# A change to a kernel

A Trainium2 kernel in raw Bass. Each change is traced through the code before it is run; then its result is given, and at the end why.

## The inputs

The reference program's inputs, by name, type and shape:

~~~text
x: float32 [2, 64, 64, 256]
L0_conv_Wq: float32 [256, 256]
L0_conv_Wk: float32 [256, 256]
L0_conv_Wv1: float32 [256, 256]
L0_conv_Wv2: float32 [256, 256]
L0_conv_Wo: float32 [256, 256]
L0_conv_ln_agg_g: float32 [256]
L0_conv_ln_agg_b: float32 [256]
L0_conv_W1: float32 [256, 512]
L0_conv_b1: float32 [512]
L0_conv_W2: float32 [512, 256]
L0_conv_b2: float32 [256]
L0_conv_ln_out_g: float32 [256]
L0_conv_ln_out_b: float32 [256]
L1_conv_mh_in_w: float32 [1160, 256]
L1_conv_mh_conv_w: float32 [640, 1, 4]
L1_conv_mh_conv_b: float32 [640]
L1_conv_mh_dt_bias: float32 [8]
L1_conv_mh_A_log: float32 [8]
L1_conv_mh_D: float32 [8]
L1_conv_mh_norm_w: float32 [512]
L1_conv_mh_out_w: float32 [256, 512]
L1_conv_mv_in_w: float32 [1160, 256]
L1_conv_mv_conv_w: float32 [640, 1, 4]
L1_conv_mv_conv_b: float32 [640]
L1_conv_mv_dt_bias: float32 [8]
L1_conv_mv_A_log: float32 [8]
L1_conv_mv_D: float32 [8]
L1_conv_mv_norm_w: float32 [512]
L1_conv_mv_out_w: float32 [256, 512]
L1_conv_fc_w: float32 [256, 1024]
L1_conv_fc_b: float32 [256]
~~~

## The kernel

This version passes the check below. Parts that the changes do not touch are left out, as marked.

~~~python
from contextlib import ExitStack
import concourse.bass as bass
from concourse import mybir
F32 = mybir.dt.float32
F32R = mybir.dt.float32r
ALU = mybir.AluOpType
ACT = mybir.ActivationFunctionType
AX_X = mybir.AxisListType.X
P = 128
BANK = 512
B, N, E = 2, 64, 256
H = 8
DK = E // H
PAIRS = H // 2
TOK = B * N * N
KT = E // P
# ... lines 17 to 20 left out
SPLIT = (("hi", "hi"), ("lo", "hi"), ("hi", "lo"))
# ... lines 22 to 32 left out
L = 64
CHUNK = 512
TT = CHUNK // P
SEQS = CHUNK // L
NCHUNK = TOK // CHUNK
A_LOG_MAX = 80.0
def need(eng, sem, value):
    if isinstance(value, int) and value <= 0:
        return
    eng.wait_ge(sem, value)
def need_apart(eng, passed, *waits):
    for sem, value in waits:
        need(eng, sem, value)
    eng.sem_inc(passed, 1)
class Tools:
    def __init__(self, nc, ctx, tag):
        self.nc, self.ctx, self.tag = nc, ctx, tag
    def sb(self, name, shape, dt=F32):
        return self.ctx.enter_context(self.nc.sbuf_tensor(f"{self.tag}_{name}", shape, dt))
    def banks(self, n=8):
        return [self.ctx.enter_context(self.nc.psum_tensor(f"{self.tag}_bank{i}", [P, BANK], F32)) for i in range(n)]
    def sem(self, name):
        return self.nc.alloc_semaphore(name=f"{self.tag}_{name}")
class Chain:
    def __init__(self, eng, sem, base=0):
        self.eng, self.sem, self.base, self.n = eng, sem, base, 0
    def mark(self, ins):
        self.n += 1
        ins.then_inc(self.sem, 1)
    def value(self):
        return self.base + self.n
    def wait(self):
        self.eng.wait_ge(self.sem, self.value())
    def link(self, ins):
        self.mark(ins)
        self.wait()
def make_identity(pool, ident, sem):
    pool.memset(ident[:, :], 0.0).then_inc(sem, 1)
# ... lines 71 to 218 stand in the diff
    DD = 22
    M = 32
    LB = 4
    NG = N // LB
    KL = 8
    JB = 4
# ... lines 225 to 230 stand in the diff
        bank = t_.banks(NB)
        X_ = [ctx.enter_context(nc.psum_tensor(f"att_x{u}", [P, BANK], F32)) for u in range(2)]
# ... lines 233 to 253 stand in the diff
        o_copied, o_stored = sem("o_copied"), [sem(f"o_stored{u}") for u in range(2)]
# ... lines 255 to 266 stand in the diff
        NORM_AT = {m + 1: k for m, k in INVERT_AT.items()}
        TURN_AT = {m + 1 + h: 2 * k + h for m, k in NORM_AT.items() for h in range(2)}
# ... lines 269 to 274 stand in the diff
                    sp.dma_start(q[b * 64:(b + 1) * 64, :],
                                 qk_dram[n * 64:(n + 1) * 64, b * N * N:(b + 1) * N * N]).then_inc(q_loaded, 16)
            def load_k(n, c):
                need(sp, scored, n * NG + (c - 1) * (KL // LB))
                for b in range(B):
                    for h2 in range(2):
# ... lines 281 to 287 stand in the diff
                    sp.dma_start(v2in[h2 * N:(h2 + 1) * N, :, :], v2_dram[c // 2, c % 2, h2]).then_inc(v2_loaded, 16)
            def load_v1(c, half):
                for h2 in range(2):
                    sp.dma_start(v1[half][h2 * N:(h2 + 1) * N, :, :],
                                 v1_dram[c // 2, c % 2, h2][:, half * (N // 2):(half + 1) * (N // 2)])\
                        .then_inc(v1_loaded[half], 16)
            def store(c, e):
                pr, b = c // 2, c % 2
                sp.wait_ge(o_copied, c * N + (e + 1) * EB)
                rows = out_dram[pr * 2 * DK:(pr + 1) * 2 * DK, b * N * N + e * EB * N:b * N * N + (e + 1) * EB * N]
# ... lines 298 to 327 stand in the diff
                        load_k(n + 1, 1)
            for u in range(2):
# ... lines 330 to 339 stand in the diff
                              v2.unsqueeze(1).broadcast_to((P, 2, d1 - d0, N)), ALU.mult).then_inc(ready, 1)
        @block.gpsimd
        def _(pool):
            for u in range(2):
                pool.memset(kb[u][:, :, :, :], 0.0).then_inc(kb_zeroed, 1)
            make_identity(pool, ident, ident_set)
            for u in range(2):
                pool.memset(w[u][:, :, :, :], 0.0).then_inc(w_zeroed, 1)
            def norm(n, k):
                pool.wait_ge(inverted, n * NK + k + 1)
# ... lines 350 to 357 stand in the diff
                if n < PAIRS and m in NORM_AT:
                    norm(n, NORM_AT[m])
        @block.vector
        def _(dve):
            def least_of(n, k):
                if k == 0:
                    dve.wait_ge(s_copied, (n + 1) * NG)
# ... lines 365 to 384 stand in the diff
                if n < PAIRS and m in LEAST_AT:
                    least_of(n, LEAST_AT[m])
                if n < PAIRS and m in INVERT_AT:
                    invert(n, INVERT_AT[m])
        @block.tensor
        def _(pe):
            pe.wait_ge(ident_set, 2)
            qv = q[:, :].rearrange("p (i l) -> p l i", l=N)
            def scores(n, g):
                c = g * LB // KL
                if g == 0:
# ... lines 396 to 416 stand in the diff
                mm.then_inc(turned, 1)
            def row(c, i):
                r = c * N + i
                if i % WB == 0:
                    pe.wait_ge(w_built, (c * 8 + i // WB + 1) * 2)
                need(pe, o_copied, r - NB + 1)
                for s in range(STRIPS):
                    if i % 2 == 0 and s == 0:
                        pe.wait_ge(av_by_dve, r // 2 + 1)
                    if i % 2 == 0 and s == DD // STRIP_D:
                        pe.wait_ge(av_by_pool, r // 2 + 1)
# ... lines 428 to 439 stand in the diff
                    scores(n, m)
                if n < PAIRS and m in TURN_AT:
                    turn(n, TURN_AT[m])
        @block.scalar
        def _(act):
            act.wait_ge(w_zeroed, 2)
            def copy_scores(n, g):
                if g == 0:
                    need(act, turned, n * (N // JB))
                act.wait_ge(scored, n * NG + g + 1)
                act.activation(raw[:, :, :, g * LB:(g + 1) * LB].rearrange("p j h l -> p l h j"),
                               X_[g % 2][:, :].rearrange("p (l h j) -> p l h j", l=LB, h=2), ACT.Copy, scale=-SCALE)\
                    .then_inc(s_copied, 1)
            def exps(n, j0, j1):
                for j in range(j0, j1):
# ... lines 455 to 462 stand in the diff
                act.wait_ge(turned, n * (N // JB) + g + 1)
                act.activation(att[n % 2][:, :, g * JB:(g + 1) * JB].rearrange("p m j -> p j m"),
                               X_[g % 2][:, :].rearrange("p (j m) -> p j m", j=JB), ACT.Copy).then_inc(t_copied, 1)
# ... lines 466 to 477 stand in the diff
                if k % 4 == 0:
                    act.wait_ge(v1_loaded[half], c * 32 + 32)
                need(act, i_done, (c * 8 + k - 1) * WB)
                for h2 in range(2):
                    r = slice(h2 * N, (h2 + 1) * N)
                    act.activation(w[k % 2][r, :, :, h2 * 16:h2 * 16 + STRIP_D],
                                   v1[half][r, (k % 4) * WB:(k % 4 + 1) * WB, :]
                                   .rearrange("p i (s d) -> p i s d", s=STRIPS), ACT.Copy).then_inc(w_built, 1)
            def evict(c, i):
                e = i // EB
                if i % EB == 0:
                    need(act, o_stored[e % 2], (c * (N // EB // 2) + e // 2) * 16 * STRIP_D)
                act.wait_ge(i_done, c * N + i + 1)
                act.activation(ev[e % 2][:, i % EB, :], bank[(c * N + i) % NB][:, :], ACT.Copy).then_inc(o_copied, 1)
                if i % WB == 1 and i // WB < 7:
# ... lines 493 to 507 stand in the diff
                    copy_scores(n, m)
                if n < PAIRS and m in TURN_AT:
                    copy_att(n, TURN_AT[m])
                if n < PAIRS:
                    exps(n, *EXPS[m])
class Carried:
    def __init__(self, nc, ctx):
        t_ = Tools(nc, ctx, "dt")
# ... lines 516 to 518 left out
        self.raw = [t_.sb(f"raw{d}", [P, n, NH]) for d in range(2)]
        self.dt = [t_.sb(f"dt{d}", [P, n, NH]) for d in range(2)]
        self.step = {s: t_.sb("dt_" + s, [P, n, NH]) for s in ("x", "e", "u", "d", "lnu", "r")}
# ... lines 522 to 524 left out
def block_mlp(nc, x, attn_dram, W, x1, mamba, carried):
    with ExitStack() as ctx:
        t_ = Tools(nc, ctx, "mlp")
        sb, sem = t_.sb, t_.sem
        bank = t_.banks()
# ... lines 530 to 532 left out
        ident = sb("ident", [P, P])
# ... lines 534 to 537 left out
        att = [sb(f"att{u}", [P, KT, CHUNK]) for u in range(2)]
        xin = [sb(f"xin{u}", [P, TT, E]) for u in range(2)]
# ... lines 540 to 551 left out
        raw, dt, step_, dtb, nega = carried.raw, carried.dt, carried.step, carried.dtb, carried.nega
        ident_set, w_loaded, eps_set = sem("ident_set"), sem("w_loaded"), sem("eps_set")
# ... lines 554 to 575 left out
        block = ctx.enter_context(nc.Block())
        @block.sync
        def _(sp):
            def load(c, u):
                if c >= NCHUNK:
                    return
                need(sp, added, 2 * c - 2)
                sp.dma_start(att[u][:, :, :], attv[:, :, c * CHUNK:(c + 1) * CHUNK]).then_inc(in_loaded[u], 16)
                sp.dma_start(xin[u][:, :, :], rows_in[c]).then_inc(in_loaded[u], 16)
            def store(c, u):
                sp.wait_ge(o_ready, c + 1)
                sp.dma_start(rows_out[c], o[u][:, :, :]).then_inc(o_stored[u], 16)
# ... lines 588 to 591 left out
            sp.dma_start(wo[:, :, :], W["Wo"].rearrange("(k p) n -> p k n", p=P)).then_inc(wo_loaded, 16)
            load(0, 0)
            for n, name in (("g1", "ln_agg_g"), ("be1", "ln_agg_b"), ("b2", "b2"), ("g2", "ln_out_g"),
                            ("be2", "ln_out_b")):
                sp.dma_start(row[n][:, :], W[name].partition_broadcast(P)).then_inc(rows_loaded, 16)
            sp.dma_start(b1[:, :], W["b1"]).then_inc(rows_loaded, 16)
            load(1, 1)
            sp.dma_start(w1[:, :, :], W["W1"].rearrange("(k p) n -> p k n", p=P)).then_inc(w_loaded, 16)
# ... lines 600 to 616 left out
        def _(pool):
            pool.memset(eps[:, :], EPS).then_inc(eps_set, 1)
            make_identity(pool, ident, ident_set)
            pool.memset(wdt[:, :, :], 0.0).then_inc(wdt_zeroed, 1)
            for d in range(2):
                pool.wait_ge(win_loaded, 16 * d + 16)
                for k in range(KT):
                    pool.tensor_copy(carried.win_hi[d][:, k], win[:, k]).then_inc(win_split, 1)
                pool.wait_ge(win_split, 2 * KT * d + KT)
                for k in range(KT):
                    pool.tensor_tensor(carried.win_lo[d][:, k], win[:, k], carried.win_hi[d][:, k], ALU.subtract)\
                        .then_inc(win_split, 1)
                pool.wait_ge(win_split, 2 * KT * d + 2 * KT)
        @block.tensor
        def _(pe):
# ... lines 632 to 717 left out
        def _(act):
# ... lines 719 to 787 left out
        def _(dve):
# ... lines 789 to 791 left out
            def layer_norm(n, c, chain, v, out, gain, bias, done):
                for t in range(TT):
                    ins = dve.bn_stats(stats[n][:, t, :], v[:, t, :])
# ... lines 795 to 873 left out
def block_mamba(nc, W2, x1, out, prev, carried, dt_dram):
    with ExitStack() as ctx:
        t_ = Tools(nc, ctx, "mb")
        sb, sem = t_.sb, t_.sem
        bank = t_.banks()
        PR_ = bank[0:3]
# ... lines 880 to 887 left out
        ident = sb("ident", [P, P])
# ... lines 889 to 892 left out
        raw, dtt, step_of_dt, dtb, nega = carried.raw, carried.dt, carried.step, carried.dtb, carried.nega
# ... lines 894 to 896 left out
        bias = sb("bias", [P, E])
        xin = [sb(f"xin{u}", [P, TT, E]) for u in range(2)]
        pv = [sb(f"pv{u}", [P, TT, E]) for u in range(2)]
        ot = [sb(f"ot{u}", [P, TT, E]) for u in range(2)]
        xT_hi, xT_lo = sb("xT_hi", [P, KT, CHUNK], F32R), sb("xT_lo", [P, KT, CHUNK], F32R)
# ... lines 902 to 929 left out
        turned, xT_copied, x_split, proj_done = sem("turned"), sem("xT_copied"), sem("x_split"), sem("proj_done")
# ... lines 931 to 939 left out
        PARTS = [(0, HN, NT, -1), (1, 0, NT, 6)]
        GROUPS = [("x", CT, XB0 + CT * P, 0)]
        for m in range(CT):
            GROUPS += [("x", m, XB0 + m * P, (m + 1) % 2), ("z", m, m * P, 2)]
        NG = len(GROUPS)
# ... lines 945 to 954 left out
        rows = {n: a.rearrange("(c t p) e -> c p t e", t=TT, p=P) for n, a in (("x", x1), ("o", prev))}
        grid = {n: a.rearrange("(b h c t q) e -> b q h c t e", b=B, h=N, t=2, q=2)
                for n, a in (("x", x1), ("o", out), ("p", prev), ("d", dt_dram[2]))}
        block = ctx.enter_context(nc.Block())
# ... lines 959 to 1115 left out
            def turn_x(c):
                pe.wait_ge(x_silued, CT * c + CT)
                for p in range(PAIR):
                    if p == 0:
                        pe.wait_ge(conv_done, GR * c + 4)
                    elif p == 1:
                        pe.wait_ge(z_silued, CT * c + CT)
                        for n, (_, _, _, first) in enumerate(PARTS):
                            if c == first + 7:
                                pe.wait_ge(dAT_ready, n + 1)
                    elif p == 2:
                        pe.wait_ge(conv_done, GR * c + GR)
                    else:
                        pe.wait_ge(xtok_copied, PAIR * c + 1)
                    for m in range(CT):
                        mm = pe.transpose(PR_[XTOK_BANK[p]][:, m * P:(m + 1) * P], xc[c % 2][:, m, p * P:(p + 1) * P],
                                          ident[:, :])
                    mm.then_inc(xtok_done, 1)
# ... lines 1134 to 1213 left out
        def _(act):
# ... lines 1215 to 1253 left out
            def exp_negative(n):
                _, n0, n1, _ = PARTS[n]
# ... lines 1256 to 1258 left out
            def log_and_inverse(n):
                _, n0, n1, _ = PARTS[n]
# ... lines 1261 to 1265 left out
            def decay_of(n):
                _, n0, n1, _ = PARTS[n]
                act.wait_ge(prod_ready, n + 1)
                act.activation(step_of_dt["u"][:, n0:n1, :], step_of_dt["u"][:, n0:n1, :], ACT.Exp).then_inc(dA_ready, 1)
            def copy_dAT(n, b):
                _, n0, n1, _ = PARTS[n]
# ... lines 1272 to 1316 left out
        def _(dve):
# ... lines 1318 to 1329 left out
            def parts_of(n):
                d, n0, n1, _ = PARTS[n]
# ... lines 1332 to 1369 left out
            def tap(c, j, back):
# ... lines 1371 to 1376 left out
                src = PR_[j % 2][:, :].rearrange("p (s t) -> p s t", s=SEQS)[:, :, 0:L - back]
# ... lines 1378 to 1394 left out
            def add_skip(c, half):
# ... lines 1396 to 1398 left out
                for q in range(2):
                    dve.wait_ge(y_done, 4 * c + 2 * half + q + 1)
                    for hp in range(2):
                        m = 2 * half + hp
                        pq = "p (a q t) -> p q a t"
                        ins = dve.scalar_tensor_tensor(
# ... lines 1405 to 1408 left out
                    ins.then_inc(y_read, 1)
# ... lines 1410 to 1414 left out
            def mean_square(c):
                dve.wait_ge(col_done, c + 1)
                dve.tensor_scalar(ms[:, :], PR_[1][:, 0:TT], 1.0 / DI, EPS, ALU.mult, ALU.add).then_inc(col_read, 1)
            def scale_out(c, t):
# ... lines 1419 to 1425 left out
                dve.scalar_tensor_tensor(out=ot[c % 2][:, t, :], in0=YA_[t // 2][:, (t % 2) * E:(t % 2 + 1) * E],
                                         scalar=rstd[:, t:t + 1], in1=pv[c % 2][:, t, :] if way(c) else bias[:, :],
                                         op0=ALU.mult, op1=ALU.add).then_inc(out_read, 1)
# ... lines 1429 to 1488 left out
def build(nc, T, out):
    def scratch(name, shape):
        return nc.dram_tensor(name, shape, F32, kind="Internal").ap()
    qk = scratch("qk_t", (2 * E, TOK))
    v = scratch("v", (TOK, 2 * E))
    mixed = scratch("mixed_t", (E, TOK))
# ... lines 1495 to 1502 stand in the diff
    dt_dram = [scratch(n, shape) for n, shape in (("dA_rows", (TOK * NH,)), ("dA_cols", (TOK * NH,)),
                                                  ("dt_raw", (TOK, NH)))]
    with ExitStack() as ctx:
        carried = Carried(nc, ctx)
        with nc.cleanup_on_exit():
            block_mlp(nc, T["x"], mixed, T, x1, W2, carried)
        block_mamba(nc, W2, x1, out, by_rows, carried, dt_dram)
def kernel(**inputs):
# ... lines 1511 to 1534 left out
    T = {n: nc.dram_tensor("in_" + n, v.shape, mybir.dt.from_np(v.dtype), kind="ExternalInput").ap()
# ... lines 1536 to 1540 left out
~~~

## The check

Each version is built for the chip and then run in the instruction-level simulator with its race detector on. The run must end, and the outputs must be finite and agree with the reference within bounds. A version can fail by a data race, a semaphore race, a deadlock, NaN or inf, wrong values, a read of memory that it has not written, or a refusal by the build. The simulator fills memory that was never written with NaN and refuses most reads of bytes that still belong to an earlier tile.

## Change 1, to the kernel above

~~~diff
--- before.py
+++ after.py
@@ -71,148 +71,7 @@
     pool.wait_ge(sem, 1)
     pool.affine_select(out=ident[:, :], in_=ident[:, :], compare_op=ALU.not_equal, fill=1.0, base=0,
                        pattern=[[-1, P]], channel_multiplier=1).then_inc(sem, 1)
-def block_projections(nc, x, W, qk_dram, v_dram):
-    STEPS = TOK // CHUNK
-    with ExitStack() as ctx:
-        t_ = Tools(nc, ctx, "prj")
-        sb, sem = t_.sb, t_.sem
-        bank = t_.banks()
-        T_, Q_, V_ = bank[0:2], bank[2:6], bank[6:8]
-        ident = sb("ident", [P, P])
-        wqk = sb("wqk", [P, 2, KT, E])
-        wv = sb("wv", [P, KT, 2, E])
-        wqk_ = {n: sb(f"wqk_{n}", [P, 2, KT, E], F32R) for n in ("hi", "lo")}
-        wv_ = {n: sb(f"wv_{n}", [P, KT, 2 * E], F32R) for n in ("hi", "lo")}
-        xin = [sb(f"xin{u}", [P, TT, E]) for u in range(2)]
-        xT = {n: [sb(f"xT{u}_{n}", [P, KT, CHUNK], F32R) for u in range(2)] for n in ("hi", "lo")}
-        w_split = sem("w_split")
-        qk = [sb(f"qk{u}", [P, 4, CHUNK]) for u in range(2)]
-        vs = [sb(f"vs{u}", [P, TT, 2 * E]) for u in range(2)]
-        ident_set, qk_w_loaded, v_w_loaded = sem("ident_set"), sem("qk_w_loaded"), sem("v_w_loaded")
-        x_loaded = [sem(f"x_loaded{u}") for u in range(2)]
-        transposed, xT_hi_ready, xT_lo_ready = sem("transposed"), sem("xT_hi_ready"), sem("xT_lo_ready")
-        qk_done, qk_by_act, qk_by_dve = sem("qk_done"), sem("qk_by_act"), sem("qk_by_dve")
-        v_done, v_by_act, v_by_dve = sem("v_done"), sem("v_by_act"), sem("v_by_dve")
-        qk_stored = [sem(f"qk_stored{u}") for u in range(2)]
-        v_stored = [sem(f"v_stored{u}") for u in range(2)]
-        block = ctx.enter_context(nc.Block())
-        rows = x.rearrange("(g t p) c -> g p t c", t=TT, p=P)
-        qk_out = qk_dram.rearrange("(m p) t -> p m t", p=P)
-        v_out = v_dram.rearrange("(g t p) c -> g p t c", t=TT, p=P)
-        def stages(eng, step):
-            step(0, 0, False)
-            step(1, 1, False)
-            with eng.Fori(1, STEPS // 2 - 1) as r:
-                step(r * 2, 0, False)
-                step(r * 2 + 1, 1, False)
-            step(STEPS - 2, 0, False)
-            step(STEPS - 1, 1, True)
-        @block.sync
-        def _(sp):
-            def load(t, u):
-                need(sp, transposed, 2 * t - 2)
-                sp.dma_start(xin[u][:, :, :], rows[t]).then_inc(x_loaded[u], 16)
-            load(0, 0)
-            for m, name in enumerate(("Wq", "Wk")):
-                sp.dma_start(wqk[:, m], W[name].rearrange("(k p) n -> p k n", p=P)).then_inc(qk_w_loaded, 16)
-            load(1, 1)
-            for m, name in enumerate(("Wv1", "Wv2")):
-                sp.dma_start(wv[:, :, m], W[name].rearrange("(k p) n -> p k n", p=P)).then_inc(v_w_loaded, 16)
-            with sp.Fori(1, STEPS // 2) as r:
-                load(r * 2, 0)
-                load(r * 2 + 1, 1)
-        @block.gpsimd
-        def _(pool):
-            make_identity(pool, ident, ident_set)
-            def store(t, u, last):
-                pool.wait_ge(qk_by_act, 2 * t + 2)
-                pool.wait_ge(qk_by_dve, 2 * t + 2)
-                pool.dma_start(qk_out[:, :, bass.ds(t * CHUNK, CHUNK)], qk[u][:, :, :]).then_inc(qk_stored[u], 16)
-                pool.wait_ge(v_by_act, 2 * t + 2)
-                pool.wait_ge(v_by_dve, 2 * t + 2)
-                pool.dma_start(v_out[t], vs[u][:, :, :]).then_inc(v_stored[u], 16)
-            stages(pool, store)
-            for u in range(2):
-                pool.wait_ge(qk_stored[u], 16 * STEPS // 2)
-                pool.wait_ge(v_stored[u], 16 * STEPS // 2)
-        TERMS = [(k, xn, wn) for k in range(KT) for xn, wn in SPLIT]
-        @block.tensor
-        def _(pe):
-            def turn(t, u):
-                pe.wait_ge(x_loaded[u], (t // 2) * 16 + 16)
-                need(pe, xT_lo_ready, 2 * t)
-                for k in range(KT):
-                    for tile in range(TT):
-                        mm = pe.transpose(T_[k][:, tile * P:(tile + 1) * P], xin[u][:, tile, k * P:(k + 1) * P],
-                                          ident[:, :])
-                    mm.then_inc(transposed, 1)
-            def step(t, u, last):
-                pe.wait_ge(xT_lo_ready, 2 * t + 2)
-                need(pe, qk_by_act, 2 * t)
-                need(pe, qk_by_dve, 2 * t)
-                for m in range(4):
-                    for i, (k, xn, wn) in enumerate(TERMS):
-                        mm = pe.matmul(Q_[m][:, :], wqk_[wn][:, m // 2, k, (m % 2) * P:(m % 2 + 1) * P],
-                                       xT[xn][u][:, k, :], start=(i == 0), stop=(i == len(TERMS) - 1))
-                    mm.then_inc(qk_done, 1)
-                if not last:
-                    turn(t + 1, 1 - u)
-                if isinstance(t, int) and t == 0:
-                    pe.wait_ge(w_split, 4)
-                for tile in range(TT):
-                    need(pe, (v_by_act, v_by_dve)[tile % 2], 2 * t + tile // 2)
-                    for i, (k, xn, wn) in enumerate(TERMS):
-                        mm = pe.matmul(V_[tile % 2][:, :], xT[xn][u][:, k, tile * P:(tile + 1) * P],
-                                       wv_[wn][:, k, :], start=(i == 0), stop=(i == len(TERMS) - 1))
-                    mm.then_inc(v_done, 1)
-            pe.wait_ge(ident_set, 2)
-            turn(0, 0)
-            pe.wait_ge(w_split, 2)
-            stages(pe, step)
-        def evacuate(eng, copy, mine):
-            by_qk, by_v = ((qk_by_act, v_by_act), (qk_by_dve, v_by_dve))[mine]
-            def copy_xT(t, u):
-                need(eng, v_done, TT * (t - 1))
-                for k in range(KT):
-                    if mine == 0:
-                        eng.wait_ge(transposed, 2 * t + k + 1)
-                        copy(xT["hi"][u][:, k, :], T_[k][:, :]).then_inc(xT_hi_ready, 1)
-                    else:
-                        eng.wait_ge(xT_hi_ready, 2 * t + k + 1)
-                        eng.tensor_tensor(xT["lo"][u][:, k, :], T_[k][:, :], xT["hi"][u][:, k, :], ALU.subtract)\
-                            .then_inc(xT_lo_ready, 1)
-            def step(t, u, last):
-                need(eng, qk_stored[u], (t // 2) * 16)
-                for m in (2 * mine, 2 * mine + 1):
-                    eng.wait_ge(qk_done, 4 * t + m + 1)
-                    copy(qk[u][:, m, :], Q_[m][:, :]).then_inc(by_qk, 1)
-                if not last:
-                    copy_xT(t + 1, 1 - u)
-                need(eng, v_stored[u], (t // 2) * 16)
-                for tile in (mine, mine + 2):
-                    eng.wait_ge(v_done, TT * t + tile + 1)
-                    copy(vs[u][:, tile, :], V_[mine][:, :]).then_inc(by_v, 1)
-            if mine == 1:
-                for n, (src, loaded, parts) in enumerate(((wqk[:, :, :, :], qk_w_loaded, wqk_),
-                                                          (wv[:, :, :, :].rearrange("p k v n -> p k (v n)"),
-                                                           v_w_loaded, wv_))):
-                    hi, lo = (parts[h][:] for h in ("hi", "lo"))
-                    eng.wait_ge(loaded, 32)
-                    copy(hi, src).then_inc(w_split, 1)
-                    eng.wait_ge(w_split, 2 * n + 1)
-                    eng.tensor_tensor(lo, src, hi, ALU.subtract).then_inc(w_split, 1)
-                    if n == 0:
-                        copy_xT(0, 0)
-            else:
-                copy_xT(0, 0)
-            stages(eng, step)
-        @block.scalar
-        def _(act):
-            evacuate(act, lambda o, i: act.activation(o, i, ACT.Copy), 0)
-        @block.vector
-        def _(dve):
-            evacuate(dve, lambda o, i: dve.tensor_copy(o, i), 1)
-def block_attention(nc, qk_dram, v_dram, out_dram):
+def block_attention(nc, x, W, qk_dram, v_dram, out_dram):
     NB = 3
     WB = 8
     EB = 4
@@ -225,6 +84,10 @@
     JK = 8
     NK = N // JK
     STEPS = N
+    XN = TOK // CHUNK
+    SUMS_BY_ACT = 5
+    FRESH = 2
+    TERMS = [(k, xn, wn) for k in range(KT) for xn, wn in SPLIT]
     with ExitStack() as ctx:
         t_ = Tools(nc, ctx, "att")
         sb, sem = t_.sb, t_.sem
@@ -233,21 +96,43 @@
         v2ps = ctx.enter_context(nc.psum_tensor("att_v2ps", [P, 3 * BANK], F32))
         ident = sb("ident", [P, P])
         q = sb("q", [P, N * N])
-        kb = [sb(f"kb{u}", [P, KL, 2, N]) for u in range(2)]
+        kb = [sb(f"kb{u}", [P, 2, KL, N]) for u in range(2)]
         raw = sb("raw", [P, N, 2, N])
         least, rsum, rinv = sb("least", [P, N, 2]), sb("rsum", [P, N, 2]), sb("rinv", [P, N, 2])
-        att = [sb(f"att{u}", [P, B * N, N]) for u in range(2)]
+        early = ExitStack()
+        with early:
+            e_ = Tools(nc, early, "att")
+            wqk = e_.sb("wqk", [P, 2, KT, E])
+            wqk_ = {n: e_.sb(f"wqk_{n}", [P, 2, KT, E], F32R) for n in ("hi", "lo")}
+            qk = [e_.sb(f"qk{u}", [P, 4, CHUNK]) for u in range(2)]
+        att = [sb("att0", [P, B * N, N])]
+        early = ExitStack()
+        with early:
+            e_ = Tools(nc, early, "att")
+            wv = e_.sb("wv", [P, KT, 2, E])
+            wv_ = {n: e_.sb(f"wv_{n}", [P, KT, 2 * E], F32R) for n in ("hi", "lo")}
+            xin = [e_.sb(f"xin{u}", [P, TT, E]) for u in range(2)]
+            xT = {n: [e_.sb(f"xT{u}_{n}", [P, KT, CHUNK], F32R) for u in range(2)] for n in ("hi", "lo")}
+            vs = [e_.sb(f"vs{u}", [P, TT, 2 * E]) for u in range(2)]
+        att.append(sb("att1", [P, B * N, N]))
+        av = [sb(f"av{u}", [P, 2, DK, N]) for u in range(2)]
+        ev = [sb(f"ev{u}", [P, EB, BANK]) for u in range(2)]
         v1, v2in = [sb(f"v1_{u}", [P, N // 2, DK]) for u in range(2)], sb("v2in", [P, N, DK])
         v2sb = sb("v2sb", [P, DK - DD, N])
-        av = [sb(f"av{u}", [P, 2, DK, N]) for u in range(2)]
         w = [sb(f"w{u}", [P, WB, STRIPS, M]) for u in range(2)]
-        ev = [sb(f"ev{u}", [P, EB, BANK]) for u in range(2)]
         ident_set, kb_zeroed, q_loaded = sem("ident_set"), sem("kb_zeroed"), sem("q_loaded")
         k_loaded = [sem(f"k_loaded{u}") for u in range(2)]
         v1_loaded, v2_loaded = [sem(f"v1_loaded{u}") for u in range(2)], sem("v2_loaded")
         scored, s_copied, least_found = sem("scored"), sem("s_copied"), sem("least_found")
+        summed = sem("summed")
         exped, inverted, normed = sem("exped"), sem("inverted"), sem("normed")
-        turned, t_copied = sem("turned"), sem("t_copied")
+        turned, t_copied, t_by_dve = sem("turned"), sem("t_copied"), sem("t_by_dve")
+        qk_w_loaded, v_w_loaded, w_split = sem("qk_w_loaded"), sem("v_w_loaded"), sem("w_split")
+        x_loaded = [sem(f"x_loaded{u}") for u in range(2)]
+        transposed, xT_hi_ready, xT_lo_ready = sem("transposed"), sem("xT_hi_ready"), sem("xT_lo_ready")
+        qk_done, v_done = sem("qk_done"), sem("v_done")
+        qk_by, v_by = [[sem(f"{n}_by_{e}") for e in ("act", "dve")] for n in ("qk", "v")]
+        qk_stored, v_stored = [[sem(f"{n}_stored{u}") for u in range(2)] for n in ("qk", "v")]
         v2_in_sb, v2_in_ps = sem("v2_in_sb"), sem("v2_in_ps")
         w_zeroed, w_built = sem("w_zeroed"), sem("w_built")
         av_by_dve, av_by_pool, i_done = sem("av_by_dve"), sem("av_by_pool"), sem("i_done")
@@ -255,12 +140,22 @@
         v1_dram = v_dram.rearrange("(b i l) (v r h d) -> v r b h l i d", b=B, i=N, v=2, r=PAIRS, h=2)[0]
         v2_dram = v_dram.rearrange("(b l j) (v r h d) -> v r b h l j d", b=B, l=N, v=2, r=PAIRS, h=2)[1]
         v2d = v2ps[:, 0:DD * N].rearrange("p (d j) -> p d j", d=DD)
+        v2raw = v2in[:, :, :].rearrange("p j d -> p d j")
+        part = [v2ps[:, u * BANK:(u + 1) * BANK] for u in range(3)]
+        T_ = [[X_[0][:, :], X_[1][:, :]], part[1:3]]
+        Q_ = [b[:, :] for b in bank] + part
+        x_rows = x.rearrange("(g t p) c -> g p t c", t=TT, p=P)
+        qk_out = qk_dram.rearrange("(m p) t -> p m t", p=P)
+        v_out = v_dram.rearrange("(g t p) c -> g p t c", t=TT, p=P)
+        def att_copied(n):
+            return 8 + n * (N // JB)
+        SCORES_AT = {v: range(4 * (v - 2), 4 * (v - 1)) for v in range(2, 6)}
+        EXPS_BESIDE = {v: v - 6 for v in range(6, 14)}
+        SUM_BESIDE = {v: v - 7 for v in range(7, 15)}
+        TURN_BESIDE = {v: v - 8 for v in range(8, 16)}
         NC = PAIRS * B
-        FIRST_EXP = 18
-        def exps_until(m):
-            k = m - FIRST_EXP + 1
-            return max(0, min(N, 2 * k if k <= 12 else 24 + 3 * (k - 12) // 2))
-        EXPS = [(exps_until(m - 1), exps_until(m)) for m in range(STEPS)]
+        PER_STEP = [0] * 18 + [2] * 12 + [1, 0, 1] + [2, 2, 1] * 8
+        EXPS = [(min(N, sum(PER_STEP[:m])), min(N, sum(PER_STEP[:m + 1]))) for m in range(STEPS)]
         exp_step = [next(m for m in range(STEPS) if EXPS[m][1] > j) for j in range(N)]
         LEAST_AT = {exp_step[k * JK] - 1: k for k in range(NK)}
         INVERT_AT = {exp_step[k * JK + JK - 1] + 2: k for k in range(NK)}
@@ -269,6 +164,10 @@
         block = ctx.enter_context(nc.Block())
         @block.sync
         def _(sp):
+            def load_x(u):
+                if u < 2 * XN:
+                    need(sp, transposed, 2 * u - 2)
+                    sp.dma_start(xin[u % 2][:, :, :], x_rows[u % XN]).then_inc(x_loaded[u % 2], 16)
             def load_q(n):
                 need(sp, scored, n * NG)
                 for b in range(B):
@@ -281,7 +180,7 @@
                         lo = (2 * b + h2) * DK
                         src = qk_dram[E + n * 64 + h2 * DK:E + n * 64 + (h2 + 1) * DK,
                                       b * N * N + c * KL * N:b * N * N + (c + 1) * KL * N]
-                        sp.dma_start(kb[c % 2][lo:lo + DK, :, h2, :], src.rearrange("p (l j) -> p l j", l=KL))\
+                        sp.dma_start(kb[c % 2][lo:lo + DK, h2, :, :], src.rearrange("p (l j) -> p l j", l=KL))\
                             .then_inc(k_loaded[c % 2], 16)
             def load_v2(c):
                 for h2 in range(2):
@@ -298,30 +197,60 @@
                 for d8 in range(STRIP_D):
                     sp.dma_start(rows.rearrange("(x d) (i j) -> d x i j", d=STRIP_D, i=EB)[d8],
                                  ev[e % 2][d8:P:16, :, d8 * N:(d8 + 1) * N]).then_inc(o_stored[e % 2], 16)
+            load_x(0)
+            for m, name in enumerate(("Wq", "Wk")):
+                sp.dma_start(wqk[:, m], W[name].rearrange("(k p) n -> p k n", p=P)).then_inc(qk_w_loaded, 16)
+            load_x(1)
+            for m, name in enumerate(("Wv1", "Wv2")):
+                sp.dma_start(wv[:, :, m], W[name].rearrange("(k p) n -> p k n", p=P)).then_inc(v_w_loaded, 16)
+            for u in range(2, XN + 2):
+                load_x(u)
             sp.wait_ge(kb_zeroed, 2)
+            for u in range(2):
+                sp.wait_ge(qk_stored[u], XN // 2 * 16)
             load_q(0)
             load_k(0, 0)
             load_k(0, 1)
+            load_x(XN + 2)
+            load_x(XN + 3)
+            load_k(0, 2)
+            load_x(XN + 4)
+            load_k(0, 3)
+            load_k(0, 4)
+            load_x(XN + 5)
+            load_k(0, 5)
+            load_k(0, 6)
+            load_x(XN + 6)
+            load_k(0, 7)
+            load_x(XN + 7)
+            load_q(1)
+            load_k(1, 0)
+            load_k(1, 1)
+            for v in range(8, 11):
+                load_x(XN + v)
+            for u in range(2):
+                sp.wait_ge(v_stored[u], XN // 4 * 16)
             load_v2(0)
             for half in range(2):
                 load_v1(0, half)
-            for k in range(2, N // KL):
-                load_k(0, k)
-            load_q(1)
-            load_k(1, 0)
-            load_k(1, 1)
+            for v in range(11, XN):
+                load_x(XN + v)
+            for u in range(2):
+                sp.wait_ge(v_stored[u], XN // 2 * 16)
             for c in range(NC):
                 n = c // 2 + 1
                 if c + 1 < NC:
                     sp.wait_ge(v2_in_ps, c + 1)
+                    sp.wait_ge(av_by_dve, c * (N // 2) + FRESH)
+                    sp.wait_ge(av_by_pool, c * (N // 2) + FRESH)
                     load_v2(c + 1)
                 for e in range(N // EB):
+                    if c % 2 == 0 and n < PAIRS and e < N // KL - 2:
+                        load_k(n, e + 2)
                     store(c, e)
                     if c + 1 < NC and e in (7, 14):
                         sp.wait_ge(w_built, (c * 8 + (4 if e == 7 else 8)) * 2)
                         load_v1(c + 1, 0 if e == 7 else 1)
-                    if c % 2 == 0 and n < PAIRS and e < N // KL - 2:
-                        load_k(n, e + 2)
                     if c % 2 == 0 and n + 1 < PAIRS and e == 9:
                         load_q(n + 1)
                         load_k(n + 1, 0)
@@ -330,10 +259,16 @@
                 sp.wait_ge(o_stored[u], 16 * STRIP_D * (B * PAIRS * N // EB // 2))
         def product(eng, t, v2_ready, ready, v2, d0, d1):
             pr, c, m = t // STEPS, t // (N // 2), t % (N // 2)
+            if t == 0:
+                eng.wait_ge(t_by_dve, N // JB // 2)
             if t % STEPS == 0:
-                eng.wait_ge(t_copied, (pr + 1) * (N // JB))
+                eng.wait_ge(t_copied, att_copied(pr))
             if m == 0:
+                eng.wait_ge(v2_loaded, c * 32 + 32)
+            if m == FRESH:
                 eng.wait_ge(v2_ready, c + 1)
+            if m < FRESH:
+                v2 = v2raw[:, d0:d1]
             need(eng, i_done, 2 * t - 2)
             a = att[pr % 2][:, t % STEPS * 2:t % STEPS * 2 + 2, :]
             eng.tensor_tensor(av[t % 2][:, :, d0:d1, :], a.unsqueeze(2).broadcast_to((P, 2, d1 - d0, N)),
@@ -350,8 +285,16 @@
                 v = raw[:, k * JK:(k + 1) * JK, :, :]
                 pool.tensor_tensor(v, v, rinv[:, k * JK:(k + 1) * JK, :].unsqueeze(3).broadcast_to((P, JK, 2, N)),
                                    ALU.mult).then_inc(normed, 1)
-            for k in range(NK):
-                norm(0, k)
+            for t in range(XN):
+                for e in range(2):
+                    pool.wait_ge(qk_by[e], 2 * t + 2)
+                pool.dma_start(qk_out[:, :, t * CHUNK:(t + 1) * CHUNK], qk[t % 2][:, :, :]).then_inc(qk_stored[t % 2], 16)
+            for v in range(XN):
+                if v in SUM_BESIDE:
+                    norm(0, SUM_BESIDE[v])
+                for e in range(2):
+                    pool.wait_ge(v_by[e], 2 * v + 2)
+                pool.dma_start(v_out[v], vs[v % 2][:, :, :]).then_inc(v_stored[v % 2], 16)
             for t in range(PAIRS * STEPS):
                 n, m = t // STEPS + 1, t % STEPS
                 product(pool, t, v2_in_sb, av_by_pool, v2sb[:, :, :], DD, DK)
@@ -365,20 +308,61 @@
                 dve.tensor_reduce(least[:, k * JK:(k + 1) * JK, :], raw[:, k * JK:(k + 1) * JK, :, :], AX_X, ALU.min)\
                     .then_inc(least_found, 1)
             def invert(n, k):
+                js = slice(k * JK, (k + 1) * JK)
                 dve.wait_ge(exped, n * NK + k + 1)
-                dve.reciprocal(rinv[:, k * JK:(k + 1) * JK, :], rsum[:, k * JK:(k + 1) * JK, :]).then_inc(inverted, 1)
+                if n == 0 or k >= SUMS_BY_ACT:
+                    dve.tensor_reduce(rsum[:, js, :], raw[:, js, :, :], AX_X, ALU.add).then_inc(summed, 1)
+                    dve.wait_ge(summed, k + 1 if n == 0 else NK + (n - 1) * (NK - SUMS_BY_ACT) + k - SUMS_BY_ACT + 1)
+                dve.reciprocal(rinv[:, js, :], rsum[:, js, :]).then_inc(inverted, 1)
             def copy_att(n, g):
                 dve.wait_ge(turned, n * (N // JB) + g + 1)
                 dve.tensor_copy(att[n % 2][:, :, g * JB:(g + 1) * JB].rearrange("p m j -> p j m"),
-                                X_[g % 2][:, :].rearrange("p (j m) -> p j m", j=JB)).then_inc(t_copied, 1)
-            for k in range(NK):
-                least_of(0, k)
-            invert(0, 0)
-            for k in range(NK):
-                if k + 1 < NK:
-                    invert(0, k + 1)
-                copy_att(0, 2 * k)
-                copy_att(0, 2 * k + 1)
+                                X_[g % 2][:, :].rearrange("p (j m) -> p j m", j=JB)).then_inc(t_by_dve, 1)
+            def split_w(n):
+                src, loaded, parts = ((wqk[:, :, :, :], qk_w_loaded, wqk_),
+                                      (wv[:, :, :, :].rearrange("p k v n -> p k (v n)"), v_w_loaded, wv_))[n]
+                hi, lo = (parts[h][:] for h in ("hi", "lo"))
+                dve.wait_ge(loaded, 32)
+                dve.tensor_copy(hi, src).then_inc(w_split, 1)
+                dve.wait_ge(w_split, 2 * n + 1)
+                dve.tensor_tensor(lo, src, hi, ALU.subtract).then_inc(w_split, 1)
+            def xT_lo(u):
+                if u < 2 * XN:
+                    for k in range(KT):
+                        dve.wait_ge(xT_hi_ready, 2 * u + k + 1)
+                        dve.tensor_tensor(xT["lo"][u % 2][:, k, :], T_[u // XN][k], xT["hi"][u % 2][:, k, :],
+                                          ALU.subtract).then_inc(xT_lo_ready, 1)
+            def evict_qk(t, m):
+                if m == 1:
+                    need(dve, qk_stored[t % 2], t // 2 * 16)
+                dve.wait_ge(qk_done, 4 * t + m + 1)
+                dve.tensor_copy(qk[t % 2][:, m, :], Q_[(4 * t + m) % 6]).then_inc(qk_by[1], 1)
+            def evict_v(v, tile):
+                if tile == 1:
+                    need(dve, v_stored[v % 2], v // 2 * 16)
+                dve.wait_ge(v_done, TT * v + tile + 1)
+                dve.tensor_copy(vs[v % 2][:, tile, :], bank[(TT * v + tile) % NB][:, :]).then_inc(v_by[1], 1)
+            split_w(0)
+            xT_lo(0)
+            for t in range(XN):
+                evict_qk(t, 1)
+                xT_lo(t + 1)
+                evict_qk(t, 3)
+                if t == 1:
+                    split_w(1)
+            for v in range(XN):
+                evict_v(v, 1)
+                xT_lo(XN + v + 1)
+                evict_v(v, 3)
+                if v == 5:
+                    least_of(0, 0)
+                    least_of(0, 1)
+                if v in EXPS_BESIDE and EXPS_BESIDE[v] + 2 < NK:
+                    least_of(0, EXPS_BESIDE[v] + 2)
+                if v in TURN_BESIDE:
+                    copy_att(0, 2 * TURN_BESIDE[v] + 1)
+                if v in SUM_BESIDE:
+                    invert(0, SUM_BESIDE[v])
             for t in range(PAIRS * STEPS):
                 n, m = t // STEPS + 1, t % STEPS
                 product(dve, t, v2_in_ps, av_by_dve, v2d, 0, DD)
@@ -396,21 +380,23 @@
                     pe.wait_ge(q_loaded, n * 32 + 32)
                 if g * LB % KL == 0:
                     pe.wait_ge(k_loaded[c % 2], (n * (N // KL // 2) + c // 2) * 64 + 64)
-                if g < 2:
-                    need(pe, t_copied, n * (N // JB) + g - 1)
+                if g < 2 and n == 0:
+                    pe.wait_ge(xT_lo_ready, 2 * XN)
+                elif g < 2:
+                    pe.wait_ge(t_copied, att_copied(n - 1) + g - 1)
                 else:
                     pe.wait_ge(s_copied, n * NG + g - 1)
                 for l4 in range(LB):
                     for b in range(B):
                         r = slice(b * 64, (b + 1) * 64)
                         mm = pe.matmul(X_[g % 2][r, l4 * P:(l4 + 1) * P], qv[r, g * LB + l4, :],
-                                       kb[c % 2][r, (g * LB + l4) % KL, :, :], start=True, stop=True)
+                                       kb[c % 2][r, :, (g * LB + l4) % KL, :], start=True, stop=True)
                 mm.then_inc(scored, 1)
             def turn(n, g):
                 if g % 2 == 0:
                     pe.wait_ge(normed, n * NK + g // 2 + 1)
                 if g >= 2:
-                    pe.wait_ge(t_copied, n * (N // JB) + g - 1)
+                    pe.wait_ge(*((t_copied, t_by_dve)[g % 2], g // 2) if n == 0 else (t_copied, att_copied(n - 1) + g - 1))
                 for j in range(JB):
                     mm = pe.transpose(X_[g % 2][:, j * P:(j + 1) * P],
                                       raw[:, g * JB + j].rearrange("p h l -> p (h l)"), ident[:, :])
@@ -428,12 +414,65 @@
                     mm = pe.matmul(bank[r % NB][s * M:(s + 1) * M, :], w[i // WB % 2][:, i % WB, s, :],
                                    av[r // 2 % 2][:, i % 2, s * STRIP_D:(s + 1) * STRIP_D, :], start=True, stop=True)
                 mm.then_inc(i_done, 1)
-            for g in range(NG):
-                scores(0, g)
-            for g in range(N // JB):
-                turn(0, g)
+            def turn_x(u):
+                if u < 2 * XN:
+                    pe.wait_ge(x_loaded[u % 2], u // 2 * 16 + 16)
+                    if u == XN:
+                        for e in range(2):
+                            pe.wait_ge(qk_by[e], 2 * XN - 2)
+                    else:
+                        need(pe, xT_lo_ready, 2 * u)
+                    for k in range(KT):
+                        for tile in range(TT):
+                            mm = pe.transpose(T_[u // XN][k][:, tile * P:(tile + 1) * P],
+                                              xin[u % 2][:, tile, k * P:(k + 1) * P], ident[:, :])
+                        mm.then_inc(transposed, 1)
+            def project_qk(t, m):
+                r = 4 * t + m - 6
+                if m == 0:
+                    pe.wait_ge(xT_lo_ready, 2 * t + 2)
+                if r >= 0:
+                    pe.wait_ge(qk_by[r % 2], r // 2 + 1)
+                for i, (k, xn, wn) in enumerate(TERMS):
+                    mm = pe.matmul(Q_[(4 * t + m) % 6], wqk_[wn][:, m // 2, k, (m % 2) * P:(m % 2 + 1) * P],
+                                   xT[xn][t % 2][:, k, :], start=(i == 0), stop=(i == len(TERMS) - 1))
+                mm.then_inc(qk_done, 1)
+            def project_v(v, tile):
+                r = TT * v + tile - NB
+                if tile == 0:
+                    pe.wait_ge(xT_lo_ready, 2 * (XN + v) + 2)
+                if v == 0:
+                    pe.wait_ge(w_split, 4)
+                    for e in range(2):
+                        pe.wait_ge(qk_by[e], 2 * XN)
+                if r >= 0:
+                    pe.wait_ge(v_by[r % 2], r // 2 + 1)
+                for i, (k, xn, wn) in enumerate(TERMS):
+                    mm = pe.matmul(bank[(TT * v + tile) % NB][:, :], xT[xn][v % 2][:, k, tile * P:(tile + 1) * P],
+                                   wv_[wn][:, k, :], start=(i == 0), stop=(i == len(TERMS) - 1))
+                mm.then_inc(v_done, 1)
+            turn_x(0)
+            pe.wait_ge(w_split, 2)
+            for t in range(XN):
+                project_qk(t, 0)
+                project_qk(t, 1)
+                turn_x(t + 1)
+                project_qk(t, 2)
+                project_qk(t, 3)
+            for v in range(XN):
+                for tile in range(TT):
+                    project_v(v, tile)
+                    if v in SCORES_AT:
+                        scores(0, SCORES_AT[v][tile])
+                    if v in TURN_BESIDE and tile < 2:
+                        turn(0, 2 * TURN_BESIDE[v] + tile)
+                    if tile == 1:
+                        turn_x(XN + v + 1)
             for t in range(PAIRS * STEPS):
                 n, m = t // STEPS + 1, t % STEPS
+                if t == 0:
+                    for e in range(2):
+                        pe.wait_ge(v_by[e], 2 * XN)
                 for i in (0, 1):
                     row(t // (N // 2), t % (N // 2) * 2 + i)
                 if n < PAIRS and m < NG:
@@ -455,8 +494,12 @@
                     if j % JK == 0:
                         act.wait_ge(least_found, n * NK + j // JK + 1)
                     for h in range(2):
-                        ins = act.activation(raw[:, j, h, :], raw[:, j, h, :], ACT.Exp, scale=-1.0,
-                                             bias=least[:, j, h:h + 1], accum_out=rsum[:, j, h:h + 1])
+                        a = raw[:, j, h, :]
+                        if n == 0 or j >= SUMS_BY_ACT * JK:
+                            ins = act.activation(a, a, ACT.Exp, scale=-1.0, bias=least[:, j, h:h + 1])
+                        else:
+                            ins = act.activation(a, a, ACT.Exp, scale=-1.0, bias=least[:, j, h:h + 1],
+                                                 accum_out=rsum[:, j, h:h + 1])
                     if j % JK == JK - 1:
                         ins.then_inc(exped, 1)
             def copy_att(n, g):
@@ -466,12 +509,13 @@
             def turn_v2(c):
                 act.wait_ge(v2_loaded, c * 32 + 32)
                 need(act, av_by_pool, c * (N // 2))
-                v = v2in[:, :, :].rearrange("p j d -> p d j")
-                act.activation(v2sb[:, :, :], v[:, DD:], ACT.Copy).then_inc(v2_in_sb, 1)
+                if c == 0:
+                    act.wait_ge(xT_lo_ready, 4 * XN)
+                act.activation(v2sb[:, :, :], v2raw[:, DD:], ACT.Copy).then_inc(v2_in_sb, 1)
                 need(act, av_by_dve, c * (N // 2))
                 for lo in range(0, DD, BANK // N):
                     hi = min(lo + BANK // N, DD)
-                    ins = act.activation(v2d[:, lo:hi], v[:, lo:hi], ACT.Copy)
+                    ins = act.activation(v2d[:, lo:hi], v2raw[:, lo:hi], ACT.Copy)
                 ins.then_inc(v2_in_ps, 1)
             def build(c, k):
                 half = k // 4
@@ -493,15 +537,53 @@
                     build(c, i // WB + 1)
                 if c + 1 < NC and i == N - 7:
                     build(c + 1, 0)
-                if c + 1 < NC and i == N - 3:
-                    turn_v2(c + 1)
-            for g in range(NG):
-                copy_scores(0, g)
-            exps(0, 0, N)
+            def xT_hi(u):
+                if u < 2 * XN:
+                    if 2 <= u < XN + 2:
+                        act.wait_ge(qk_done, 4 * (u - 1))
+                    elif u >= XN + 2:
+                        act.wait_ge(v_done, TT * (u - XN - 1))
+                    for k in range(KT):
+                        act.wait_ge(transposed, 2 * u + k + 1)
+                        act.activation(xT["hi"][u % 2][:, k, :], T_[u // XN][k], ACT.Copy).then_inc(xT_hi_ready, 1)
+            def evict_qk(t, m):
+                if m == 0:
+                    need(act, qk_stored[t % 2], t // 2 * 16)
+                act.wait_ge(qk_done, 4 * t + m + 1)
+                act.activation(qk[t % 2][:, m, :], Q_[(4 * t + m) % 6], ACT.Copy).then_inc(qk_by[0], 1)
+            def evict_v(v, tile):
+                if tile == 0:
+                    need(act, v_stored[v % 2], v // 2 * 16)
+                act.wait_ge(v_done, TT * v + tile + 1)
+                act.activation(vs[v % 2][:, tile, :], bank[(TT * v + tile) % NB][:, :], ACT.Copy).then_inc(v_by[0], 1)
+            xT_hi(0)
+            for t in range(XN):
+                evict_qk(t, 0)
+                xT_hi(t + 1)
+                evict_qk(t, 2)
+            for v in range(XN):
+                evict_v(v, 0)
+                if v in SCORES_AT:
+                    for g in SCORES_AT[v][:2]:
+                        copy_scores(0, g)
+                if v in TURN_BESIDE:
+                    copy_att(0, 2 * TURN_BESIDE[v])
+                xT_hi(XN + v + 1)
+                if v in EXPS_BESIDE:
+                    exps(0, EXPS_BESIDE[v] * JK, EXPS_BESIDE[v] * JK + JK // 2)
+                evict_v(v, 2)
+                if v in SCORES_AT:
+                    for g in SCORES_AT[v][2:]:
+                        copy_scores(0, g)
+                if v in EXPS_BESIDE:
+                    exps(0, EXPS_BESIDE[v] * JK + JK // 2, EXPS_BESIDE[v] * JK + JK)
+            build(0, 0)
             turn_v2(0)
-            build(0, 0)
             for t in range(PAIRS * STEPS):
                 n, m = t // STEPS + 1, t % STEPS
+                c = t // (N // 2)
+                if c + 1 < NC and t % (N // 2) == N // 2 - 1:
+                    turn_v2(c + 1)
                 for i in (0, 1):
                     evict(t // (N // 2), t % (N // 2) * 2 + i)
                 if n < PAIRS and m < NG:
@@ -1495,8 +1577,7 @@
     x1 = scratch("x1", (TOK, E))
     by_rows = scratch("by_rows", (TOK, E))
     with nc.cleanup_on_exit():
-        block_projections(nc, T["x"], T, qk, v)
-        block_attention(nc, qk, v, mixed)
+        block_attention(nc, T["x"], T, qk, v, mixed)
     W = {d: {n[3:]: a for n, a in T.items() if n.startswith(d + "_")} for d in ("mh", "mv")}
     W["mh"]["fc_b"] = T["fc_b"]
     W2 = (W["mh"], W["mv"])
~~~

### Trace

1. The hunks in order.
- `block_projections` is removed; its work moves into `block_attention(nc, x, W, ...)`.
- New constants `XN`, `SUMS_BY_ACT`, `FRESH`, `TERMS`.
- SBUF layout: `kb` reordered; two `early` stacks (`wqk`, `wqk_`, `qk`; then `wv`, `wv_`, `xin`, `xT`, `vs`) are freed before `att0` and before `att1`, `av`, `ev`. New semaphores `summed`, `t_by_dve`, and the projection ones.
- PSUM views `part`, `T_`, `Q_`; schedules `SCORES_AT`, `EXPS_BESIDE`, `SUM_BESIDE`, `TURN_BESIDE`; `att_copied`.
- SP: `load_x`, a new load order, `v_stored` waits, `load_v2` gates.
- `product`: new waits; `v2raw` while `m < FRESH`.
- Pool: stores of `qk` and `vs`, with norms between.
- DVE, PE and ACT: projection steps interleaved with pair 0 of the attention; sums partly on DVE; `turn_v2` moved.
- `build`: one call instead of two.

2. Sizes. `XN` = 8192/512 = 16. First early group: `wqk` 4 KiB, `wqk_` 8, `qk` 16, in all 28 KiB, under `att0`'s 32. Second group, from the same base as `att1`: `wv` 0–4 KiB, `wv_` 4–12, `xin` 12–20, `xT` hi0 20–24, hi1 24–28, lo0 28–32, lo1 32–36, `vs0` 36–44, `vs1` 44–52. Afterwards `att1` takes 0–32, `av0` 32–48, `av1` 48–64, `ev` 64–80. The permanent tensors are the old ones, so the total does not grow. Every alias needs an order, taken below.

3. PSUM in the qk phase. `Q_` cycles six banks by `(4 * t + m) % 6`; t = 15 uses 0 to 3. `turn_x(16)` writes `part[1]` and `part[2]`, which are `Q_[4]` and `Q_[5]`, last filled by items 58 and 59 (t = 14, m = 2 and 3). It waits `qk_by[e]` ≥ 30, and each engine's 30th eviction is exactly that item. `project_v(0, 0)` waits both at 32 before reusing `bank`. Closed.

4. `xT` reuse. `xT_hi(16)` waits `qk_done` ≥ 60, t = 14; `xT_hi(17)` waits 64; `xT_hi(18)` waits `v_done` ≥ 4. DVE's lo writes follow `xT_hi_ready`, so they inherit the wait. `load_x(u)` waits `transposed` ≥ 2u-2, which covers turn u-2. Closed.

5. Can the interleave deadlock? At v = 2, PE does g = 0, 1, then `turn_x(19)`, whose load precedes `load_k(0, 2)` on SP. That load needs `scored` ≥ 2, already reached; g = 4 at v = 3 uses it. `load_k(0, 7)` needs 12, reached at v = 4, and is read at g = 14, v = 5. `load_x(26)` precedes SP's `v_stored` ≥ 64 wait; `turn_x(27)` at v = 10 needs stores v = 0 to 7 only. Pool's store of v = 7 follows `norm(0, 0)`, which needs DVE's `invert(0, 0)` at v = 7 and `exped` from v = 6. ACT's `exps` at v = 6 needs `least_of(0, 0)` from v = 5. `turn(0, 2)` at v = 9 needs `norm(0, 1)`, which needs `invert(0, 1)` at v = 8. The last group is the same pattern. No cycle.

6. Does `scores(1, 0)` overwrite `X_[0]` too early? It waits `t_copied` ≥ 8 + 0 - 1 = 7, yet g = 14 is ACT's eighth copy, and g = 15 is DVE's. But PE runs `row(0, 0)` first, which waits `av_by_dve` ≥ 1, and DVE's product 0 waits `t_by_dve` ≥ 8 and `t_copied` ≥ 8. Ordered. For later pairs the count 8 + 16(n-1) + g - 1 is exact.

7. Sums. For n = 0 every k sets `summed`, 8 in all; for n ≥ 1, k = 5 to 7 add three each, and the target 8 + 3(n-1) + k - 4 matches. ACT's accumulators cover j < 40. The reciprocal's read of `rsum` after the reduction has its own wait, needed because the Trainium skill's vector page says the pipeline flush alone does not make a same-engine read-after-write safe.

8. Alias of `att0`. Its first writer is `copy_att(0, 0)`, behind `turned`, behind the scores, behind `q_loaded`, which SP issues after `qk_stored[u]` ≥ 128. All stores out of `qk` have landed. Closed.

9. Alias of `av` over `vs`. Which wait puts the last stores, `pool.dma_start(v_out[v], vs[v % 2][:, :, :])` for v = 14 and 15, before DVE's first product? DVE's t = 0 waits `t_by_dve` ≥ 8, `t_copied` ≥ 8 and `v2_loaded` ≥ 32; `i_done` has target -2 and is skipped. `v2_ready` is only waited at m = 2.
- `v2_loaded` comes from `load_v2(0)`, issued after `v_stored[u]` ≥ 64, so only v = 0 to 7.
- `t_copied` and `t_by_dve` lead back to `normed` ≥ 8, and `norm(0, 7)` stands on Pool at v = 14, before that store.
- DVE's own `evict_v(15, 1)` waits `v_stored[1]` ≥ 7·16 = 112, so v = 13. `evict_v(14, 1)` waits v = 12.
- The waits for 128 stand on SP, and nothing that t = 0 or 1 needs follows them there.

10. Bytes. `av[0][:, :, 0:22, :]` writes 22·64·4 = 5632 bytes at 32 KiB and again at 40 KiB, so 32–37.5 and 40–45.5 KiB. `vs0` is 36–44 and `vs1` 44–52, so both stores' sources are overwritten. Pool's product writes 37.5–40 and 45.5–48 KiB just after issuing the same store, and issue is not completion: the Trainium skill's DMA page gives the completion semaphore as the ordering available. `av1` at t = 1 hits `vs1` at 48–52, also with `i_done` target 0.

11. The gap is real in time: the store of v = 15 is issued after `evict_v(15, 3)`, and DVE has only `copy_att(0, 15)` before product 0. That page puts a DMA's fixed cost alone near 2 µs.

12. Other places: `v2in` reload waits `av_by_*` at c·32 + 2, matching `FRESH`; `turn_v2(0)` waits `xT_lo_ready` ≥ 64 before writing `v2ps`. `att1` is first written long after PE's last projection. These close.

13. Forecast: the build and counts hold, no cycle appears, and the one open access is the product's write into `av0` and `av1` over `vs` bytes that two store DMAs may still be reading. Nothing on any schedule orders them, so a data race is expected first; late overwritten values would only follow from it.

Verdict before the run: it fails with a data race (chance of passing: 8 in 100).

### Result

The version read memory that it had not written, or went out of bounds.

~~~text
RuntimeError: Attempt to read data for sbuf tensor att_vs1 (id: 30) accessed memory that's potentially conflicting with
  - att_av0 (line 51, 
~~~

## Trying a fix

Steps 9 to 11 found it: `att_vs1` at 44–52 KiB is still a store's source when `att_av0` at 32–48 KiB is written. The message is cut after `line 51,`. DVE and Pool both write there, so both need `v_stored` at 128; the shared `product` serves both.

~~~diff
--- before.py
+++ after.py
@@ -262,4 +262,6 @@
             if t == 0:
                 eng.wait_ge(t_by_dve, N // JB // 2)
+                for u in range(2):
+                    eng.wait_ge(v_stored[u], XN // 2 * 16)
             if t % STEPS == 0:
                 eng.wait_ge(t_copied, att_copied(pr))
~~~

Each `v_stored` semaphore receives eight stores of 16, so 128 means every read of `vs0` and `vs1` has landed. Program order then covers `av1` at t = 1. Pool issues all sixteen stores before its first product, so neither wait can deadlock, and no space is added. The remaining risk is a second fault hidden behind this one in the later pairs, such as the moved `turn_v2` or the `FRESH` products; their printed counts close. Chance of passing: 82 in 100.

The patched version passed the check.

The run confirms that holding both engines' first products until `v_stored[u]` reaches 128 removes the refusal; the patched version was not run on a chip. It cures the fault: product 0 writes over `vs0` and `vs1`, and the two waits cover the last stores out of both. It gives up the overlap of the first products with the last stores. Keeping `vs` outside the `early` stack would also remove this overlap, for 16 KiB more. With `STRIPS`, a left-out constant, taken as 4, the tensors then come to about 212 KiB per partition against roughly 208 KiB usable, so it probably does not fit; it was not tried.

## Why change 1 failed

The message shows the refusal that decided: a store that reads a released tensor after its bytes were written under a new tensor's name is stopped.

Before the change these bytes were safe because `vs` belonged to `block_projections`, whose Pool queue ended by waiting `v_stored[u]` to `16 * STEPS // 2`.

A chip is exposed: per the Trainium skill's DMA page, only the completion semaphore says the data has landed, so overwritten V values may reach `v_out`.

The trace in hindsight. Steps 9 to 11 hold, and the passing run bears them out. The wrong step is 13: "a data race is expected first". It assumed that an unordered pair must be reported by the race detector. The check also says that the simulator "refuses most reads of bytes that still belong to an earlier tile". Step 10 already had one byte range under two tensor names, with a DMA that outlives its buffer's name as the reader, which comes close to that refusal, though here the other tile is the later one. The trace never asked which of the two checks meets the access.

Step 12 closes `att1` with "first written long after PE's last projection", which holds, but by an order that it does not name: `copy_att` waits `turned`, and PE issues the transposes of pair 1 after every `project_v`. No other fault appeared in the patched version's run.

To carry over. When a change places a new tensor over a released one, follow each engine's first write of the new tensor back to the last uses of the old bytes; where such a use is a DMA, back to its full completion count. Expect that an overlap between two names may be reported as a read of another tile's bytes, not only as a race.
